# A change to a kernel

A Trainium2 kernel in Tile for eight cores. Each change is traced through the code before it is run; then its result is given, and at the end why.

## The inputs

From the reference program:

~~~python
kernel_name = 'mk_xattn_ffn_d1_seqx_r4_d2e700'
~~~

The reference program's inputs, by name, type and shape, before any split over the cores:

~~~text
x: bfloat16 [4, 512, 256]
ctx_1024: bfloat16 [4, 64, 256]
L0_xattn_Wq: bfloat16 [256, 256]
L0_xattn_bq: bfloat16 [256]
L0_xattn_Wk: bfloat16 [256, 256]
L0_xattn_bk: bfloat16 [256]
L0_xattn_Wv: bfloat16 [256, 256]
L0_xattn_bv: bfloat16 [256]
L0_xattn_We: bfloat16 [256, 256]
L0_xattn_be: bfloat16 [256]
L0_ffn_router_w: bfloat16 [256, 8]
L0_ffn_router_b: bfloat16 [8]
L0_ffn_expert_up: bfloat16 [8, 1024, 256]
L0_ffn_expert_down: bfloat16 [8, 256, 1024]
~~~

## The kernel

This version passes the check below.

~~~python
import contextlib
from concourse import mybir
from concourse import bass
from concourse.libnrt import PhysicalAddress, get_dma_mask_from_physical, logical_to_physical_core_id
ACT = mybir.ActivationFunctionType
ALU = mybir.AluOpType
AX = mybir.AxisListType
ET = mybir.EngineType
BF = mybir.dt.bfloat16
F32 = mybir.dt.float32
I32 = mybir.dt.int32
U32 = mybir.dt.uint32
def input_shard_spec():
    return {
        "x": (("core_a", "core_b"), "hbm", None),
        "ctx_1024": (("core_a", "core_b"), None, None),
        "L0_ffn_expert_up": (None, ("core_a", "core_b", "hbm"), None),
        "L0_ffn_expert_down": ("hbm", None, ("core_a", "core_b")),
    }
def kernel(tc, ins, outs):
    nc = tc.nc
    x = ins["x"]
    ctx = ins["ctx_1024"]
    pre = "L0_xattn_"
    out = outs[0]
    NE = 8
    with contextlib.ExitStack() as es:
        cp = es.enter_context(tc.sbuf_pool(name="consts", bufs=1))
        wp = es.enter_context(tc.sbuf_pool(name="weights", bufs=1))
        sp = es.enter_context(tc.sbuf_pool(name="work", bufs=1))
        hp = es.enter_context(tc.sbuf_pool(name="hid", bufs=5))
        pS = es.enter_context(tc.psum_pool(name="pS", bufs=2))
        pO = es.enter_context(tc.psum_pool(name="pO", bufs=1))
        pB = es.enter_context(tc.psum_pool(name="pB", bufs=2))
        es.enter_context(tc.manual_schedule(engines={ET.PE, ET.Activation, ET.DVE, ET.Pool, ET.SP}))
        def ps_s(shape, dt, name):
            return pS.tile(shape, dt, name=name, tag="s")
        def ps_o(i, shape, dt, name):
            return pO.tile(shape, dt, name=name, tag=f"o{i}")
        def ps_b(shape, dt, name):
            return pB.tile(shape, dt, name=name, tag="b")
        xt = sp.tile([128, 2, 256], BF, name="xt")
        ctx_sb = sp.tile([64, 256], BF, name="ctx_sb")
        wq = wp.tile([128, 2, 256], BF, name="wq")
        wk = wp.tile([128, 2, 256], BF, name="wk")
        wv = wp.tile([128, 2, 256], BF, name="wv")
        we = wp.tile([128, 2, 256], BF, name="we")
        rw = wp.tile([128, 2, 8], BF, name="rw")
        bia = cp.tile([128, 4, 256], BF, name="bia")
        rbb = cp.tile([128, 8], BF, name="rbb")
        def wview(n):
            return ins[n][:, :].rearrange("(k p) d -> p k d", p=128)
        nc.vector.memset(bia[:, 0:2], 0.0)
        nc.vector.memset(bia[:, 2:4], 0.0)
        def rview(n):
            return ins[n][:].rearrange("(o d) -> o d", o=1)
        def bview(n, w):
            return ins[n][:].rearrange("(o d) -> o d", o=1).to_broadcast([128, w])
        up_nat = wp.tile([128, NE, 256], BF, name="up_nat")
        dn_nat = wp.tile([128, 2, 4, 256], BF, name="dn_nat")
        nc.sync.dma_start(out=xt[:], in_=x[0].rearrange("(t p) d -> p t d", p=128))
        nc.scalar.dma_start(out=ctx_sb[:], in_=ctx[0])
        nc.scalar.preload_act_table_set("natural_log_exp_and_others")
        nc.sync.dma_start(out=wq[:], in_=wview(pre + "Wq"))
        nc.scalar.dma_start(out=wk[:], in_=wview(pre + "Wk"))
        nc.sync.dma_start(out=bia[0:1, 0, :], in_=rview(pre + "bq"))
        nc.scalar.dma_start(out=bia[0:1, 1, :], in_=rview(pre + "bk"))
        nc.sync.dma_start(out=up_nat[:], in_=ins["L0_ffn_expert_up"][:, :, :].rearrange("e f d -> f e d"))
        nc.sync.dma_start(out=wv[:], in_=wview(pre + "Wv"))
        nc.sync.dma_start(out=bia[0:1, 2, :], in_=rview(pre + "bv"))
        for k in range(2):
            nc.sync.dma_start(out=dn_nat[:, k], in_=ins["L0_ffn_expert_down"][:, k * 128:(k + 1) * 128, :].rearrange("e p f -> p e f"))
        nc.sync.dma_start(out=rw[:], in_=ins["L0_ffn_router_w"][:, :].rearrange("(k p) e -> p k e", p=128))
        nc.sync.dma_start(out=rbb[:], in_=bview("L0_ffn_router_b", 8))
        nc.sync.dma_start(out=we[:], in_=wview(pre + "We"))
        nc.sync.dma_start(out=bia[0:1, 3, :], in_=rview(pre + "be"))
        ident = cp.tile([128, 128], BF, name="ident")
        tri = cp.tile([128, 128], BF, name="tri")
        ones = cp.tile([128, 128], BF, name="ones")
        zer = cp.tile([128, 512], BF, name="zer")
        mask = cp.tile([128, 8, 64], BF, name="mask")
        sel = cp.tile([128, 4, 2, 64], BF, name="sel")
        iota256 = cp.tile([128, 256], BF, name="iota256")
        iota512 = cp.tile([128, 512], mybir.dt.int16, name="iota512")
        outTs = sp.tile([128, 2, 768], BF, name="outTs")
        o7 = sp.tile([128, 2, 256], BF, name="o7")
        iota8 = cp.tile([128, 4, 2], F32, name="iota8")
        eps = cp.tile([128, 1], F32, name="eps")
        zero8 = cp.tile([128, 8], F32, name="zero8")
        vbd = sp.tile([128, 8, 2, 17], BF, name="vbd")
        negm = sp.tile([128, 2, 2, 128], BF, name="negm")
        nc.vector.memset(eps[:], 1e-5)
        nc.vector.memset(vbd[:], 0.0)
        nc.vector.memset(vbd[0:64, :, 0, 16:17], 1.0)
        nc.vector.memset(vbd[64:128, :, 1, 16:17], 1.0)
        nc.vector.memset(negm[:], 0.0)
        nc.vector.memset(zero8[:], 0.0)
        nc.gpsimd.memset(ones[:], 1.0)
        nc.gpsimd.affine_select(out=ident[:], in_=ones[:], compare_op=ALU.is_equal, fill=0.0, base=0, pattern=[[-1, 128]], channel_multiplier=1)
        nc.gpsimd.memset(mask[:], 0.25)
        nc.gpsimd.affine_select(out=mask[:], in_=mask[:], compare_op=ALU.is_ge, fill=0.0, base=0, pattern=[[-16, 8], [0, 64]], channel_multiplier=1)
        nc.gpsimd.affine_select(out=mask[:], in_=mask[:], compare_op=ALU.is_ge, fill=0.0, base=15, pattern=[[16, 8], [0, 64]], channel_multiplier=-1)
        every = sp.tile([128, 2, 8, 256], BF, name="every")
        up_own = [wp.tile([128, 2, 2, 128], BF, name=f"up_own{g}") for g in range(4)]
        dn_own = [wp.tile([128, 2, 256], BF, name=f"dn_own{g}") for g in range(4)]
        up_all = [wp.tile([128, 8, 512], BF, name=f"up_all{g}") for g in range(4)]
        dn_all = [wp.tile([128, 8, 512], BF, name=f"dn_all{g}") for g in range(4)]
        cc = es.enter_context(tc.collective(
            replica_groups=[list(range(8))], sems=10,
            shared_outs=[t_[:] for t_ in up_all] + [t_[:] for t_ in dn_all] + [every[:]]))
        sem_i = [0]
        def bcast(dst, src):
            cs = cc.sems[sem_i[0]]
            sem_i[0] += 1
            inc = cc.remote_dma_broadcast_einops(dst, src, remote_sem=cs, repeat="R p f -> S p R f")
            cc.wait_inc(cs, inc, acquire=[dst])
        w_ps = {}
        def up_tp(g, pool=ps_s):
            tp = pool([128, 2, 2, 128], BF, f"tp_up{g}")
            for k in range(2):
                for e in range(2):
                    nc.tensor.transpose(tp[:, k, e, :], up_nat[:, g + 4 * e, k * 128:(k + 1) * 128], ident[:])
            w_ps["u", g] = tp
        def up_send(g, ev=nc.scalar.copy):
            ev(up_own[g][:], w_ps["u", g][:])
            bcast(up_all[g][:], up_own[g][:].rearrange("p k e f -> p (k e f)"))
        def dn_tp(g, pool=ps_s):
            tp = pool([128, 2, 256], BF, f"tp_dn{g}")
            for fh in range(2):
                for k in range(2):
                    nc.tensor.transpose(tp[:, fh, k * 128:(k + 1) * 128], dn_nat[:, k, g, fh * 128:(fh + 1) * 128], ident[:])
            w_ps["d", g] = tp
        def dn_send(g, ev=nc.scalar.copy):
            ev(dn_own[g][:], w_ps["d", g][:])
            bcast(dn_all[g][:], dn_own[g][:].rearrange("p h d -> p (h d)"))
        def up_w(e, k, f):
            return up_all[e // 2][:, f, (k * 2 + e % 2) * 128:(k * 2 + e % 2 + 1) * 128]
        def dn_w(e, f, d):
            o_ = (f % 2) * 256 + d * 128
            return dn_all[e // 2][:, (f // 2) * 2 + e % 2, o_:o_ + 128]
        warm_ps = ps_o(1, [128, 512], F32, "warm")
        def warm(n):
            for r in range(n):
                nc.tensor.matmul(warm_ps[:, 0:128], ones[:], ones[:], start=True, stop=True)
        warm(22)
        xn = sp.tile([128, 2, 256], BF, name="xn")
        xnT = sp.tile([128, 2, 2, 128], BF, name="xnT")
        qT = sp.tile([128, 2, 2, 128], BF, name="qT")
        st1 = sp.tile([128, 2, 6], F32, name="st1")
        mv1 = sp.tile([128, 2, 2], F32, name="mv1")
        rs1 = sp.tile([128, 2], F32, name="rs1")
        for t in range(2):
            nc.vector.bn_stats(out=st1[:, t, :], in_=xt[:, t, :])
            nc.vector.bn_aggr(out=mv1[:, t, :], in_=st1[:, t, :])
            nc.scalar.activation(rs1[:, t:t + 1], mv1[:, t, 1:2], ACT.Ln, bias=eps[:])
            nc.scalar.activation(rs1[:, t:t + 1], rs1[:, t:t + 1], ACT.Exp, scale=-0.5)
        for t in range(2):
            nc.vector.tensor_scalar(out=xn[:, t, :], in0=xt[:, t, :], scalar1=mv1[:, t, 0:1], scalar2=rs1[:, t:t + 1], op0=ALU.subtract, op1=ALU.mult)
        nc.gpsimd.memset(sel[:], 1.0)
        nc.gpsimd.affine_select(out=sel[:], in_=sel[:], compare_op=ALU.is_equal, fill=0.0, base=0, pattern=[[-2, 4], [-1, 2], [0, 64]], channel_multiplier=1)
        nc.gpsimd.affine_select(out=tri[:], in_=ones[:], compare_op=ALU.is_ge, fill=0.0, base=0, pattern=[[1, 128]], channel_multiplier=-1)
        nc.gpsimd.iota(iota8[:], pattern=[[1, 4], [4, 2]], base=0, channel_multiplier=0, allow_small_or_imprecise_dtypes=True)
        nc.gpsimd.iota(iota256[:], pattern=[[1, 256]], base=1, channel_multiplier=0, allow_small_or_imprecise_dtypes=True)
        ctxT = sp.tile([128, 2, 2, 64], BF, name="ctxT")
        tpc = ps_s([128, 2, 64], BF, "tp_ctx")
        for k in range(2):
            nc.tensor.transpose(tpc[:, k, :], ctx_sb[:, k * 128:(k + 1) * 128], ident[0:64, 0:64])
        nc.scalar.copy(ctxT[:], tpc[:].unsqueeze(2).to_broadcast([128, 2, 2, 64]))
        warm(9)
        for t in range(2):
            tp = ps_b([128, 2, 128], BF, "tp_x")
            for k in range(2):
                nc.tensor.transpose(tp[:, k, :], xn[:, t, k * 128:(k + 1) * 128], ident[:])
            nc.scalar.copy(xnT[:, t], tp[:])
            if t == 0:
                kps = ps_s([128, 2, 64], F32, "kps")
                for m in range(2):
                    for k in range(2):
                        nc.tensor.matmul(kps[:, m, :], wk[:, k, m * 128:(m + 1) * 128], ctxT[:, k, 0, :], start=(m == 0 and k == 0), stop=False, skip_group_check=True)
        qps = [ps_o(t, [128, 2, 128], F32, f"qps{t}") for t in range(2)]
        def q_main(t):
            for m in range(2):
                for k in range(2):
                    nc.tensor.matmul(qps[t][:, m, :], wq[:, k, m * 128:(m + 1) * 128], xnT[:, t, k, :], start=(m == 0 and k == 0), stop=False, skip_group_check=True)
        q_main(0)
        for m in range(2):
            nc.tensor.matmul(kps[:, m, :], bia[:, 1, m * 128:(m + 1) * 128], ones[:, 0:64], start=False, stop=True, skip_group_check=True)
        ksb = sp.tile([128, 2, 64], BF, name="ksb")
        nc.vector.tensor_copy(out=ksb[:], in_=kps[:])
        kbd = [sp.tile([128, 8, 64], BF, name=f"kbd{m}") for m in range(2)]
        for m in range(2):
            nc.vector.tensor_tensor(out=kbd[m][:], in0=ksb[:, m, :].unsqueeze(1).to_broadcast([128, 8, 64]), in1=mask[:], op=ALU.mult)
        for t in range(2):
            if t == 1:
                q_main(1)
            for m in range(2):
                nc.tensor.matmul(qps[t][:, m, :], bia[:, 0, m * 128:(m + 1) * 128], ones[:, 0:128], start=False, stop=True, skip_group_check=True)
            nc.scalar.copy(qT[:, :, t, :], qps[t][:])
        nmT = sp.tile([128, 2, 256], BF, name="nmT")
        STs = []
        def scores(g, t):
            S = ps_s([128, 8, 64], F32, f"S{g}{t}") if g == 0 else ps_o(t, [128, 8, 64], F32, f"S{g}{t}")
            nc.tensor.matmul(S[:].rearrange("p h s -> p (h s)"), qT[:, g, t, :], kbd[g][:].rearrange("p h s -> p (h s)"), start=True, stop=True)
            nc.vector.tensor_reduce(out=negm[:, t, g, 0:8], in_=S[:], axis=AX.X, op=ALU.max, negate=True)
        def st_first(g):
            ST = ps_b([128, 4, 256], F32, f"ST{g}")
            for jj in range(4):
                nc.tensor.matmul(ST[:, jj, :], kbd[g][:, 2 * jj:2 * jj + 2, :].rearrange("p h s -> p (h s)"),
                                 qT[:, g].rearrange("p t n -> p (t n)"), start=(jj % 2 == 0), stop=False, skip_group_check=True)
            STs.append(ST)
        def nm_transpose(g):
            tp = ps_s([128, 2, 128], BF, f"tp_m{g}")
            for t in range(2):
                nc.tensor.transpose(tp[:, t, :], negm[:, t, g, :], ident[:])
            if g == 0:
                nc.scalar.copy(nmT[:, g, :], tp[:].rearrange("p t n -> p (t n)"))
            else:
                nc.vector.tensor_copy(out=nmT[:, g, :], in_=tp[:].rearrange("p t n -> p (t n)"))
        eT = sp.tile([128, 8, 256], BF, name="eT")
        def st_second(g):
            for jj in range(4):
                nc.tensor.matmul(STs[g][:, jj, :], sel[:, jj].rearrange("p c s -> p (c s)"), nmT[:, g, :],
                                 start=False, stop=True, skip_group_check=True)
        def st_exp(g):
            for hf in range(2):
                nc.scalar.activation(eT[:, g * 4 + hf * 2:g * 4 + hf * 2 + 2, :], STs[g][:, hf * 2:hf * 2 + 2, :], ACT.Exp)
        scores(0, 0)
        up_tp(0, ps_b)
        up_send(0)
        scores(0, 1)
        scores(1, 0)
        scores(1, 1)
        vps = ps_b([128, 256], F32, "vps")
        for k in range(2):
            nc.tensor.matmul(vps[:], ctxT[:, k].rearrange("p c s -> p (c s)"), wv[:, k, :], start=(k == 0), stop=False)
        nc.tensor.matmul(vps[:], ones[:], bia[:, 2, :], start=False, stop=True)
        for c in range(2):
            nc.scalar.copy(vbd[c * 64:(c + 1) * 64, :, c, 0:16],
                           vps[c * 64:(c + 1) * 64, :].rearrange("p (j c d) -> p j c d", c=2, d=16)[:, :, c, :])
        st_first(0)
        nm_transpose(0)
        dn_tp(0)
        st_second(0)
        dn_send(0)
        st_exp(0)
        st_first(1)
        nc.gpsimd.iota(iota512[:], pattern=[[1, 512]], base=0, channel_multiplier=0, allow_small_or_imprecise_dtypes=True)
        nc.gpsimd.memset(zer[:], 0.0)
        nc.gpsimd.memset(outTs[:, :, 0:512], 0.0)
        nc.gpsimd.memset(o7[:], 0.0)
        nm_transpose(1)
        csum = ps_s([128, 8], F32, "csum")
        for k in range(2):
            nc.tensor.matmul(csum[:], ones[:], rw[:, k, :], start=(k == 0), stop=(k == 1))
        rwc = sp.tile([128, 2, 8], F32, name="rwc")
        rwh = sp.tile([128, 2, 8], BF, name="rwh")
        rwl = sp.tile([128, 2, 8], BF, name="rwl")
        nc.vector.scalar_tensor_tensor(out=rwc[:], in0=csum[:].unsqueeze(1).to_broadcast([128, 2, 8]), scalar=-1.0 / 256.0, in1=rw[:], op0=ALU.mult, op1=ALU.add)
        nc.vector.tensor_copy(out=rwh[:], in_=rwc[:])
        nc.vector.tensor_tensor(out=rwl[:], in0=rwc[:], in1=rwh[:], op=ALU.subtract)
        st_second(1)
        st_exp(1)
        x2l = sp.tile([128, 256], BF, name="x2l")
        x2 = sp.tile([128, 2, 256], F32, name="x2")
        x2b = sp.tile([128, 2, 256], BF, name="x2b")
        xn2 = sp.tile([128, 2, 256], BF, name="xn2")
        x2T = sp.tile([128, 2, 2, 128], BF, name="x2T")
        oTs = sp.tile([128, 2, 2, 128], BF, name="oTs")
        def attn_av(g):
            ops = ps_o(g, [128, 2, 4, 2, 17], F32, f"ops{g}")
            for t in range(2):
                for jj in range(4):
                    j = g * 4 + jj
                    nc.tensor.matmul(ops[:, t, jj].rearrange("p c d -> p (c d)"), eT[:, j, t * 128:(t + 1) * 128],
                                     vbd[:, j].rearrange("p c d -> p (c d)"), start=(t == 0 and jj == 0), stop=True, skip_group_check=True)
            rc = sp.tile([128, 16], F32, name=f"rc{g}")
            o = sp.tile([128, 16, 16], BF, name=f"o{g}")
            opv = ops.rearrange("p t j c d -> p (t j c) d")
            nc.vector.reciprocal(rc[:], opv[:, :, 16])
            nc.vector.tensor_tensor(out=o[:], in0=opv[:, :, 0:16], in1=rc[:].unsqueeze(2).to_broadcast([128, 16, 16]), op=ALU.mult)
            return o
        def attn_ot(g, tp, o):
            for t in range(2):
                nc.tensor.transpose(tp[:, t, :], o[:, t * 8:(t + 1) * 8, :].rearrange("p h d -> p (h d)"), ident[:])
            nc.vector.tensor_copy(out=oTs[:, g], in_=tp[:])
        def attn_we(g):
            for t in range(2):
                nc.tensor.matmul(aps[t][:], oTs[:, g, t, :], we[:, g, :], start=False, stop=(g == 1), skip_group_check=True)
        o_0 = attn_av(0)
        up_tp(1)
        aps = [None, None]
        for t in range(2):
            aps[t] = ps_b([128, 256], F32, f"aps{t}")
        attn_ot(0, ps_s([128, 2, 128], BF, "tp_o0"), o_0)
        up_send(1, nc.vector.tensor_copy)
        for t in range(2):
            nc.tensor.matmul(aps[t][:], ident[:], xt[:, t, :], start=True, stop=False, skip_group_check=True)
            nc.tensor.matmul(aps[t][:], ones[:], bia[:, 3, :], start=False, stop=False, skip_group_check=True)
        attn_we(0)
        o_1 = attn_av(1)
        dn_tp(1)
        dn_send(1)
        up_tp(2)
        up_send(2)
        attn_ot(1, ps_o(0, [128, 2, 128], BF, "tp_o1"), o_1)
        attn_we(1)
        oT_ps = [None, None]
        def zero_oT(i):
            oT_ps[i] = ps_o(i, [128, 2, 256], F32, f"oT_ps{i}")
            nc.tensor.matmul(oT_ps[i][:].rearrange("p d n -> p (d n)"), zer[:, 0:128], zer[:], start=True, stop=True)
        def rezero(i, n):
            for r in range(n):
                nc.tensor.matmul(oT_ps[i][:, r % 2, :], zer[:, 0:128], zer[:, 0:256], start=True, stop=True)
        st2 = sp.tile([128, 2, 6], F32, name="st2")
        mv2 = sp.tile([128, 2, 2], F32, name="mv2")
        rs2 = sp.tile([128, 2], F32, name="rs2")
        zero_oT(1)
        rezero(1, 2)
        nc.vector.bn_stats(out=st2[:, 0, :], in_=aps[0][:])
        nc.scalar.copy(x2b[:, 1, :], aps[1][:])
        nc.scalar.copy(x2b[:, 0, :], aps[0][:])
        nc.vector.bn_aggr(out=mv2[:, 0, :], in_=st2[:, 0, :])
        nc.vector.bn_stats(out=st2[:, 1, :], in_=aps[1][:])
        nc.vector.bn_aggr(out=mv2[:, 1, :], in_=st2[:, 1, :])
        for t in range(2):
            nc.scalar.activation(rs2[:, t:t + 1], mv2[:, t, 1:2], ACT.Ln, bias=eps[:])
            nc.scalar.activation(rs2[:, t:t + 1], rs2[:, t:t + 1], ACT.Exp, scale=-0.5)
        for t in (1, 0):
            tp = ps_s([128, 2, 128], BF, "tp_x2")
            for k in range(2):
                nc.tensor.transpose(tp[:, k, :], x2b[:, t, k * 128:(k + 1) * 128], ident[:])
            nc.vector.tensor_copy(out=x2T[:, t], in_=tp[:])
        for t in range(2):
            nc.scalar.copy(x2[:, t, :], aps[t][:])
        nc.gpsimd.tensor_tensor(out=x2l[:], in0=x2[:, 1, :], in1=x2b[:, 1, :], op=ALU.subtract)
        def make_xn2(t):
            nc.vector.tensor_scalar(out=xn2[:, t, :], in0=x2b[:, t, :], scalar1=mv2[:, t, 0:1], scalar2=rs2[:, t:t + 1], op0=ALU.subtract, op1=ALU.mult)
        make_xn2(0)
        rezero(1, 4)
        lps = ps_s([128, 2, 8], F32, "lps")
        for t in range(2):
            for k in range(2):
                for w_ in (rwh, rwl):
                    nc.tensor.matmul(lps[:, t, :], x2T[:, t, k, :], w_[:, k, :], start=(t == 0 and k == 0 and w_ is rwh), stop=(k == 1 and w_ is rwl), skip_group_check=True)
        lg = sp.tile([128, 2, 8], F32, name="lg")
        for t in range(2):
            nc.vector.scalar_tensor_tensor(out=lg[:, t, :], in0=lps[:, t, :], scalar=rs2[:, t:t + 1], in1=rbb[:], op0=ALU.mult, op1=ALU.add)
        mx = sp.tile([128, 2, 8], F32, name="mx")
        mi = sp.tile([128, 2, 8], U32, name="mi")
        for t in range(2):
            nc.vector.max(out=mx[:, t, :], in_=lg[:, t, :])
        for t in range(2):
            nc.vector.max_index(out=mi[:, t, :], in_max=mx[:, t, :], in_values=lg[:, t, :])
        nmx = sp.tile([128, 2], F32, name="nmx")
        nc.vector.tensor_scalar(out=nmx[:], in0=mx[:, :, 0], scalar1=-1.0, scalar2=None, op0=ALU.mult)
        rezero(1, 8)
        oh = sp.tile([128, 2, 2, 8], F32, name="oh")
        nc.vector.tensor_tensor(out=oh[:].rearrange("p t k e -> p t k e"),
                                in0=iota8[:].rearrange("p l h -> p (l h)").unsqueeze(1).unsqueeze(1).to_broadcast([128, 2, 2, 8]),
                                in1=mi[:, :, 0:2].unsqueeze(3).to_broadcast([128, 2, 2, 8]), op=ALU.is_equal)
        M = sp.tile([128, 2, 8], BF, name="M")
        nc.vector.tensor_tensor(out=M[:], in0=oh[:, :, 0, :], in1=oh[:, :, 1, :], op=ALU.add)
        make_xn2(1)
        ex = sp.tile([128, 2, 8], F32, name="ex")
        for t in range(2):
            nc.scalar.activation(ex[:, t, :], mx[:, t, :], ACT.Exp, bias=nmx[:, t:t + 1])
        nc.scalar.preload_act_table(ACT.Gelu)
        rps = ps_s([128, 3, 8], F32, "rps")
        nc.tensor.matmul(rps[:, 2, :], ones[:], M[:, 0, :], start=True, stop=False, skip_group_check=True)
        nc.tensor.matmul(rps[:, 2, :], ones[:], M[:, 1, :], start=False, stop=True, skip_group_check=True)
        nc.tensor.matmul(rps[:, 0, :], tri[:], M[:, 0, :], start=False, stop=True, skip_group_check=True)
        nc.tensor.matmul(rps[:, 1, :], tri[:], M[:, 1, :], start=False, stop=False, skip_group_check=True)
        nc.tensor.matmul(rps[:, 1, :], ones[:], M[:, 0, :], start=False, stop=True, skip_group_check=True)
        ci = sp.tile([128, 16], I32, name="ci")
        cnt, ofi = ci[:, 0:8], ci[:, 8:16]
        nc.vector.tensor_scalar(out=cnt, in0=rps[:, 2, :], scalar1=1.0, scalar2=None, op0=ALU.max)
        rk = sp.tile([128, 2, 8], F32, name="rk")
        nc.vector.tensor_tensor(out=rk[:], in0=rps[:, 0:2, :], in1=M[:], op=ALU.mult)
        P = sp.tile([128, 2, NE, 256], BF, name="P")
        tp_w = ps_o(0, [128, 2, 512], BF, "tp_w")
        dn_tp(2, lambda *a: tp_w[:, 0].rearrange("p (a b) -> p a b", a=2))
        up_tp(3, lambda *a: tp_w[:, 1].rearrange("p (a b c) -> p a b c", a=2, b=2))
        rezero(1, 2)
        def build_P(e, ts=(0, 1)):
            for t in ts:
                nc.vector.tensor_scalar(out=P[:, t, e, :], in0=iota256[:], scalar1=rk[:, t, e:e + 1], scalar2=None, op0=ALU.is_equal)
        build_P(0)
        why = "counts are at least 1 and at most 256 by construction"
        _, cnt_pe = nc.values_load_multi_w_load_instructions(ci[0:1, 0:8], engines=[ET.PE], min_val=1, max_val=256, skip_runtime_bounds_check_because=why)
        _, cnt_ac = nc.values_load_multi_w_load_instructions(ci[0:1, 0:8], engines=[ET.Activation], min_val=1, max_val=256, skip_runtime_bounds_check_because=why)
        incl = sp.tile([128, 8], F32, name="incl")
        offs = sp.tile([128, 8], F32, name="offs")
        cf = sp.tile([128, 8], F32, name="cf")
        dn_send(2, nc.vector.tensor_copy)
        nc.vector.tensor_copy(out=cf[:], in_=rps[:, 2, :])
        build_P(1)
        nc.vector.tensor_tensor_scan(out=incl[:], data0=cf[:], data1=zero8[:], initial=0.0, op0=ALU.add, op1=ALU.add)
        build_P(2)
        nc.vector.tensor_tensor(out=offs[:], in0=incl[:], in1=cf[:], op=ALU.subtract)
        nc.vector.memset(offs[:, NE - 1:NE], 512.0)
        sm = sp.tile([128, 2], F32, name="sm")
        wt = sp.tile([128, 2, 2], F32, name="wt")
        nc.vector.tensor_reduce(out=sm[:], in_=ex[:], axis=AX.X, op=ALU.add)
        nc.vector.tensor_copy(out=ofi, in_=offs[:])
        build_P(3, (0,))
        nc.vector.reciprocal(sm[:], sm[:])
        posm = sp.tile([128, 2, 8], F32, name="posm")
        nc.vector.scalar_tensor_tensor(out=posm[:], in0=rk[:], scalar=-1.0, in1=offs[:].unsqueeze(1).to_broadcast([128, 2, 8]), op0=ALU.add, op1=ALU.add)
        nc.vector.tensor_tensor(out=wt[:], in0=ex[:, :, 0:2], in1=sm[:].unsqueeze(2).to_broadcast([128, 2, 2]), op=ALU.mult)
        build_P(3, (1,))
        pos = sp.tile([128, 2, 2], F32, name="pos")
        pj = sp.tile([128, 2, 2, 8], F32, name="pj")
        nc.vector.tensor_tensor(out=pj[:], in0=oh[:], in1=posm[:].unsqueeze(2).to_broadcast([128, 2, 2, 8]), op=ALU.mult)
        build_P(4, (0,))
        nc.vector.tensor_reduce(out=pos[:], in_=pj[:], axis=AX.X, op=ALU.add)
        w7k = sp.tile([128, 2, 2], F32, name="w7k")
        w7 = sp.tile([128, 2], F32, name="w7")
        nc.vector.tensor_tensor(out=w7k[:], in0=wt[:], in1=oh[:, :, :, NE - 1], op=ALU.mult)
        build_P(4, (1,))
        nc.vector.tensor_reduce(out=w7[:], in_=w7k[:], axis=AX.X, op=ALU.add)
        why = why_off = "offsets are partial sums of counts that total 512"
        _, off_dv = nc.values_load_multi_w_load_instructions(ci[0:1, 8:16], engines=[ET.DVE], min_val=0, max_val=512, skip_runtime_bounds_check_because=why)
        off_ac = []
        dv7 = nc.vector.shape_register(0)
        def load_cnt_dv():
            _, cnt_dv = nc.values_load_multi_w_load_instructions(ci[0:1, 7:8], engines=[ET.DVE], min_val=1, max_val=256, skip_runtime_bounds_check_because="counts are at least 1 and at most 256 by construction")
            nc.vector.move_shape([dv7], [[(1, cnt_dv[0]), (256, 2)]])
        def load_off_ac():
            off_ac.extend(nc.values_load_multi_w_load_instructions(ci[0:1, 8:16], engines=[ET.Activation], min_val=0, max_val=512, skip_runtime_bounds_check_because=why_off)[1])
        Pw2 = sp.tile([128, 2, 2, 512], BF, name="Pw2")
        Pw = sp.tile([128, 2, 512], BF, name="Pw")
        Pw7 = sp.tile([128, 2, 256], BF, name="Pw7")
        PwT = sp.tile([128, 6, 256], BF, name="PwT")
        pe_sr, ac2, ac4 = {}, {}, {}
        xg, hid = {}, {}
        def gather(e):
            pe_sr[e] = nc.tensor.shape_register(e)
            nc.tensor.move_shape([pe_sr[e]], [[(1, cnt_pe[e])]])
            ac2[e] = nc.scalar.shape_register(2 * e)
            ac4[e] = nc.scalar.shape_register(2 * e + 1)
            nc.scalar.move_shape([ac2[e], ac4[e]], [[(1, cnt_ac[e]), (256, 2)], [(1, cnt_ac[e]), (256, 4)]])
            gps = ps_s([128, 2, 256], F32, "gps")
            for d in range(2):
                for t in range(2):
                    nc.tensor.matmul(gps[:, d, :].shape_from_register(pe_sr[e]), xn2[:, t, d * 128:(d + 1) * 128],
                                     P[:, t, e, :].shape_from_register(pe_sr[e]), start=(t == 0), stop=(t == 1))
            xg[e] = sp.tile([128, 2, 256], BF, name=f"xg{e}")
            nc.scalar.activation(xg[e][:].shape_from_register(ac2[e]), gps[:].shape_from_register(ac2[e]), ACT.Copy)
            hid[e] = hp.tile([128, 8, 256], BF, name="h")
        def up(e, hf):
            ups = ps_b([128, 4, 256], F32, "ups")
            for f4 in range(4):
                f = hf * 4 + f4
                for k in range(2):
                    nc.tensor.matmul(ups[:, f4, :].shape_from_register(pe_sr[e]), up_w(e, k, f),
                                     xg[e][:, k, :].shape_from_register(pe_sr[e]), start=(k == 0), stop=(k == 1))
            nc.scalar.activation(hid[e][:, hf * 4:hf * 4 + 4, :].shape_from_register(ac4[e]), ups[:].shape_from_register(ac4[e]), ACT.Gelu)
        def down(e, hf):
            o_ = oT_ps[e % 2]
            for d in range(2):
                for f in range(hf * 4, hf * 4 + 4):
                    nc.tensor.matmul(o_[:, d, :].shape_from_register(pe_sr[e]), dn_w(e, f, d),
                                     hid[e][:, f, :].shape_from_register(pe_sr[e]), start=(f == 0 and d == 0), stop=(f == 7), skip_group_check=True)
            if hf == 1:
                if e == NE - 1:
                    nc.vector.tensor_copy(out=o7[:].shape_from_register(dv7), in_=o_[:].shape_from_register(dv7))
                elif e % 2 == 0:
                    nc.vector.tensor_copy(out=outTs[:, :, bass.ds(off_dv[e], 256)], in_=o_[:])
                else:
                    nc.scalar.copy(outTs[:, :, bass.ds(off_ac[e], 256)], o_[:])
        def pw_build(t):
            for k in range(2):
                nc.vector.tensor_scalar(out=Pw2[:, t, k, :], in0=iota512[:], scalar1=pos[:, t, k:k + 1], scalar2=wt[:, t, k:k + 1], op0=ALU.is_equal, op1=ALU.mult)
            nc.vector.tensor_tensor(out=Pw[:, t, :], in0=Pw2[:, t, 0, :], in1=Pw2[:, t, 1, :], op=ALU.add)
        def pw7_build():
            for t in range(2):
                nc.vector.tensor_scalar(out=Pw7[:, t, :], in0=iota256[:], scalar1=rk[:, t, 7:8], scalar2=w7[:, t:t + 1], op0=ALU.is_equal, op1=ALU.mult)
        def pw_transpose(s2):
            tp = ps_s([128, 2, 256], BF, "tp_p")
            for s in range(2):
                for t in range(2):
                    nc.tensor.transpose(tp[:, s, t * 128:(t + 1) * 128], Pw[:, t, (s2 * 2 + s) * 128:(s2 * 2 + s + 1) * 128], ident[:])
            nc.vector.tensor_copy(out=PwT[:, s2 * 2:s2 * 2 + 2, :], in_=tp[:])
        def pw7_transpose():
            tp = ps_s([128, 2, 256], BF, "tp_p7")
            for s in range(2):
                for t in range(2):
                    nc.tensor.transpose(tp[:, s, t * 128:(t + 1) * 128], Pw7[:, t, s * 128:(s + 1) * 128], ident[:])
            nc.vector.tensor_copy(out=PwT[:, 4:6, :], in_=tp[:])
        gather(0)
        up_send(3)
        up(0, 0)
        gather(1)
        up(0, 1)
        zero_oT(0)
        load_off_ac()
        gather(2)
        for e in range(NE - 2):
            up(e + 1, 0)
            down(e, 0)
            up(e + 1, 1)
            down(e, 1)
            if e + 5 < NE:
                build_P(e + 5)
            if e + 3 < NE:
                gather(e + 3)
            if e == 0:
                dn_tp(3)
                dn_send(3, nc.vector.tensor_copy)
            if e in (1, 2):
                pw_build(e - 1)
            if e == 3:
                pw7_build()
            if e in (4, 5):
                pw_transpose(e - 4)
        load_cnt_dv()
        up(7, 0)
        pw7_transpose()
        down(6, 0)
        down(6, 1)
        up(7, 1)
        down(7, 0)
        oS = sp.tile([128, 6, 256], BF, name="oS")
        yps = [ps_b([128, 256], F32, f"yps{t}") for t in (1, 0)][::-1]
        nc.tensor.matmul(yps[1][:], ident[:], x2b[:, 1, :], start=True, stop=False)
        nc.tensor.matmul(yps[1][:], ident[:], x2l[:], start=False, stop=False)
        yo = sp.tile([128, 2, 256], BF, name="yo")
        def combine(s, t):
            nc.tensor.matmul(yps[t][:], PwT[:, s, t * 128:(t + 1) * 128], oS[:, s, :], start=(s == 0 and t == 0), stop=(s == 5))
        for s2 in range(2):
            tp = ps_s([128, 2, 256], BF, "tp_s")
            for s in range(2):
                for d in range(2):
                    nc.tensor.transpose(tp[:, s, d * 128:(d + 1) * 128], outTs[:, d, (s2 * 2 + s) * 128:(s2 * 2 + s + 1) * 128], ident[:])
            if s2 == 0:
                nc.vector.tensor_copy(out=oS[:, 0:2, :], in_=tp[:])
            else:
                nc.scalar.copy(oS[:, 2:4, :], tp[:])
        down(7, 1)
        for s in range(4):
            combine(s, 0)
        tp7 = [ps_o(s, [128, 256], BF, f"tp_7{s}") for s in range(2)]
        for s in range(2):
            for d in range(2):
                nc.tensor.transpose(tp7[s][:, d * 128:(d + 1) * 128], o7[:, d, s * 128:(s + 1) * 128], ident[:])
        nc.vector.tensor_copy(out=oS[:, 4, :], in_=tp7[0][:])
        nc.scalar.copy(oS[:, 5, :], tp7[1][:])
        for s in range(4):
            combine(s, 1)
        for t in range(2):
            combine(4, t)
            combine(5, t)
        nc.vector.tensor_tensor(out=yo[:, 0, :], in0=yps[0][:], in1=x2[:, 0, :], op=ALU.add)
        nc.scalar.copy(yo[:, 1, :], yps[1][:])
        of = out[:, :, :].rearrange("b l d -> (b l) d").rearrange("(r t p) d -> t p r d", r=8, p=128)
        for arm in tc.SwitchCoreId([ET.Pool, ET.SP], n=256):
            rank = arm.logical % 8
            phys = [logical_to_physical_core_id(arm.logical - rank + r, arm.node_id_4, trn_type="TRN2") for r in range(8)]
            masks = [get_dma_mask_from_physical(p_, phys[0]) for p_ in phys]
            dst = PhysicalAddress.from_phys(phys[0])
            for t in range(2):
                cc.remote_dma(every[:, t, rank], yo[:, t, :], remote_sem=cc.sems[8 + t],
                              pid=dst.pnc, routing_id=dst.rid, dma_engine_mask=masks[rank])
                if rank == 0:
                    cc.wait_inc(cc.sems[8 + t], sum(m.bit_count() for m in masks), acquire=[every[:, t]])
            if rank == 0:
                for t in range(2):
                    nc.sync.dma_start(out=of[t], in_=every[:, t])
~~~

## The check

Each version is built for the chip and then run in the instruction-level simulator with its race detector on. The run must end, and the outputs must be finite and agree with the reference within bounds. A version can fail by a data race, a semaphore race, a deadlock, NaN or inf, wrong values, a read of memory that it has not written, or a refusal by the build. The simulator fills memory that was never written with NaN and refuses most reads of bytes that still belong to an earlier tile. Tile gives a tile its slot at its first write; tiles of one tag take their slots in the order in which the code first writes them, while other ready work may be reordered; a deadlock over slots is found when the kernel is built.

## Change 1, to the kernel above

~~~diff
--- before.py
+++ after.py
@@ -63,8 +63,6 @@
         nc.scalar.preload_act_table_set("natural_log_exp_and_others")
         nc.sync.dma_start(out=wq[:], in_=wview(pre + "Wq"))
         nc.scalar.dma_start(out=wk[:], in_=wview(pre + "Wk"))
-        nc.sync.dma_start(out=bia[0:1, 0, :], in_=rview(pre + "bq"))
-        nc.scalar.dma_start(out=bia[0:1, 1, :], in_=rview(pre + "bk"))
         nc.sync.dma_start(out=up_nat[:], in_=ins["L0_ffn_expert_up"][:, :, :].rearrange("e f d -> f e d"))
         nc.sync.dma_start(out=wv[:], in_=wview(pre + "Wv"))
         nc.sync.dma_start(out=bia[0:1, 2, :], in_=rview(pre + "bv"))
@@ -97,6 +95,8 @@
         nc.vector.memset(zero8[:], 0.0)
         nc.gpsimd.memset(ones[:], 1.0)
         nc.gpsimd.affine_select(out=ident[:], in_=ones[:], compare_op=ALU.is_equal, fill=0.0, base=0, pattern=[[-1, 128]], channel_multiplier=1)
+        nc.gpsimd.dma_start(out=bia[0:1, 1, :], in_=rview(pre + "bk"))
+        nc.gpsimd.dma_start(out=bia[0:1, 0, :], in_=rview(pre + "bq"))
         nc.gpsimd.memset(mask[:], 0.25)
         nc.gpsimd.affine_select(out=mask[:], in_=mask[:], compare_op=ALU.is_ge, fill=0.0, base=0, pattern=[[-16, 8], [0, 64]], channel_multiplier=1)
         nc.gpsimd.affine_select(out=mask[:], in_=mask[:], compare_op=ALU.is_ge, fill=0.0, base=15, pattern=[[16, 8], [0, 64]], channel_multiplier=-1)
@@ -224,8 +224,8 @@
         def st_exp(g):
             for hf in range(2):
                 nc.scalar.activation(eT[:, g * 4 + hf * 2:g * 4 + hf * 2 + 2, :], STs[g][:, hf * 2:hf * 2 + 2, :], ACT.Exp)
+        up_tp(0, ps_b)
         scores(0, 0)
-        up_tp(0, ps_b)
         up_send(0)
         scores(0, 1)
         scores(1, 0)
@@ -261,11 +261,11 @@
         st_second(1)
         st_exp(1)
         x2l = sp.tile([128, 256], BF, name="x2l")
+        x2b = sp.tile([128, 256], BF, name="x2b")
         x2 = sp.tile([128, 2, 256], F32, name="x2")
-        x2b = sp.tile([128, 2, 256], BF, name="x2b")
         xn2 = sp.tile([128, 2, 256], BF, name="xn2")
-        x2T = sp.tile([128, 2, 2, 128], BF, name="x2T")
-        oTs = sp.tile([128, 2, 2, 128], BF, name="oTs")
+        x2T = sp.tile([128, 2, 256], BF, name="x2T")
+        oTs = sp.tile([128, 2, 256], BF, name="oTs")
         def attn_av(g):
             ops = ps_o(g, [128, 2, 4, 2, 17], F32, f"ops{g}")
             for t in range(2):
@@ -282,22 +282,28 @@
         def attn_ot(g, tp, o):
             for t in range(2):
                 nc.tensor.transpose(tp[:, t, :], o[:, t * 8:(t + 1) * 8, :].rearrange("p h d -> p (h d)"), ident[:])
-            nc.vector.tensor_copy(out=oTs[:, g], in_=tp[:])
+            nc.vector.tensor_copy(out=oTs[:, g, :], in_=tp[:].rearrange("p t n -> p (t n)"))
         def attn_we(g):
             for t in range(2):
-                nc.tensor.matmul(aps[t][:], oTs[:, g, t, :], we[:, g, :], start=False, stop=(g == 1), skip_group_check=True)
+                nc.tensor.matmul(aps[:, t, 0:256], oTs[:, g, t * 128:(t + 1) * 128], we[:, g, :], start=False, stop=(g == 1), skip_group_check=True)
+            for d in range(2):
+                nc.tensor.matmul(xTp[:, d, 0:256], we[:, g, d * 128:(d + 1) * 128], oTs[:, g, :], start=False, stop=(g == 1), skip_group_check=True)
         o_0 = attn_av(0)
         up_tp(1)
-        aps = [None, None]
-        for t in range(2):
-            aps[t] = ps_b([128, 256], F32, f"aps{t}")
         attn_ot(0, ps_s([128, 2, 128], BF, "tp_o0"), o_0)
-        up_send(1, nc.vector.tensor_copy)
-        for t in range(2):
-            nc.tensor.matmul(aps[t][:], ident[:], xt[:, t, :], start=True, stop=False, skip_group_check=True)
-            nc.tensor.matmul(aps[t][:], ones[:], bia[:, 3, :], start=False, stop=False, skip_group_check=True)
+        up_send(1)
+        o_1 = attn_av(1)
+        aps = ps_b([128, 2, 512], F32, "aps")
+        xTp = ps_b([128, 2, 512], F32, "xTp")
+        for t in range(2):
+            nc.tensor.matmul(aps[:, t, 0:256], ident[:], xt[:, t, :], start=True, stop=False, skip_group_check=True)
+            nc.tensor.matmul(aps[:, t, 0:256], ones[:], bia[:, 3, :], start=False, stop=False, skip_group_check=True)
+        for d in range(2):
+            for t in range(2):
+                nc.tensor.matmul(xTp[:, d, t * 128:(t + 1) * 128], xt[:, t, d * 128:(d + 1) * 128], ident[:], start=(t == 0), stop=False, skip_group_check=True)
+            for t in range(2):
+                nc.tensor.matmul(xTp[:, d, t * 128:(t + 1) * 128], bia[:, 3, d * 128:(d + 1) * 128], ones[:], start=False, stop=False, skip_group_check=True)
         attn_we(0)
-        o_1 = attn_av(1)
         dn_tp(1)
         dn_send(1)
         up_tp(2)
@@ -314,37 +320,35 @@
         st2 = sp.tile([128, 2, 6], F32, name="st2")
         mv2 = sp.tile([128, 2, 2], F32, name="mv2")
         rs2 = sp.tile([128, 2], F32, name="rs2")
+        dn_tp(2)
         zero_oT(1)
-        rezero(1, 2)
-        nc.vector.bn_stats(out=st2[:, 0, :], in_=aps[0][:])
-        nc.scalar.copy(x2b[:, 1, :], aps[1][:])
-        nc.scalar.copy(x2b[:, 0, :], aps[0][:])
-        nc.vector.bn_aggr(out=mv2[:, 0, :], in_=st2[:, 0, :])
-        nc.vector.bn_stats(out=st2[:, 1, :], in_=aps[1][:])
-        nc.vector.bn_aggr(out=mv2[:, 1, :], in_=st2[:, 1, :])
-        for t in range(2):
-            nc.scalar.activation(rs2[:, t:t + 1], mv2[:, t, 1:2], ACT.Ln, bias=eps[:])
-            nc.scalar.activation(rs2[:, t:t + 1], rs2[:, t:t + 1], ACT.Exp, scale=-0.5)
-        for t in (1, 0):
-            tp = ps_s([128, 2, 128], BF, "tp_x2")
-            for k in range(2):
-                nc.tensor.transpose(tp[:, k, :], x2b[:, t, k * 128:(k + 1) * 128], ident[:])
-            nc.vector.tensor_copy(out=x2T[:, t], in_=tp[:])
-        for t in range(2):
-            nc.scalar.copy(x2[:, t, :], aps[t][:])
-        nc.gpsimd.tensor_tensor(out=x2l[:], in0=x2[:, 1, :], in1=x2b[:, 1, :], op=ALU.subtract)
-        def make_xn2(t):
-            nc.vector.tensor_scalar(out=xn2[:, t, :], in0=x2b[:, t, :], scalar1=mv2[:, t, 0:1], scalar2=rs2[:, t:t + 1], op0=ALU.subtract, op1=ALU.mult)
-        make_xn2(0)
         rezero(1, 4)
+        for t in range(2):
+            nc.vector.bn_stats(out=st2[:, t, :], in_=aps[:, t, 0:256])
+        for t in range(2):
+            nc.vector.bn_aggr(out=mv2[:, t, :], in_=st2[:, t, :])
+        for d in range(2):
+            nc.scalar.copy(x2T[:, d, :], xTp[:, d, 0:256])
+        dn_send(2)
+        nc.scalar.activation(rs2[:], mv2[:, :, 1], ACT.Ln, bias=eps[:])
+        nc.scalar.activation(rs2[:], rs2[:], ACT.Exp, scale=-0.5)
         lps = ps_s([128, 2, 8], F32, "lps")
         for t in range(2):
             for k in range(2):
                 for w_ in (rwh, rwl):
-                    nc.tensor.matmul(lps[:, t, :], x2T[:, t, k, :], w_[:, k, :], start=(t == 0 and k == 0 and w_ is rwh), stop=(k == 1 and w_ is rwl), skip_group_check=True)
+                    nc.tensor.matmul(lps[:, t, :], x2T[:, k, t * 128:(t + 1) * 128], w_[:, k, :], start=(t == 0 and k == 0 and w_ is rwh), stop=(k == 1 and w_ is rwl), skip_group_check=True)
+        l1 = sp.tile([128, 2, 8], F32, name="l1")
         lg = sp.tile([128, 2, 8], F32, name="lg")
-        for t in range(2):
-            nc.vector.scalar_tensor_tensor(out=lg[:, t, :], in0=lps[:, t, :], scalar=rs2[:, t:t + 1], in1=rbb[:], op0=ALU.mult, op1=ALU.add)
+        nmr = sp.tile([128, 2], F32, name="nmr")
+        nc.vector.tensor_tensor(out=l1[:], in0=lps[:], in1=rs2[:].unsqueeze(2).to_broadcast([128, 2, 8]), op=ALU.mult)
+        nc.vector.scalar_tensor_tensor(out=nmr[:], in0=mv2[:, :, 0], scalar=-1.0, in1=rs2[:], op0=ALU.mult, op1=ALU.mult)
+        nc.vector.tensor_tensor(out=lg[:], in0=l1[:], in1=rbb[:].unsqueeze(1).to_broadcast([128, 2, 8]), op=ALU.add)
+        for t in range(2):
+            nc.scalar.activation(xn2[:, t, :], aps[:, t, 0:256], ACT.Identity, scale=rs2[:, t:t + 1], bias=nmr[:, t:t + 1])
+        nc.scalar.copy(x2[:], aps[:, :, 0:256])
+        nc.scalar.preload_act_table(ACT.Gelu)
+        nc.gpsimd.tensor_copy(out=x2b[:], in_=x2[:, 1, :])
+        nc.gpsimd.tensor_tensor(out=x2l[:], in0=x2[:, 1, :], in1=x2b[:], op=ALU.subtract)
         mx = sp.tile([128, 2, 8], F32, name="mx")
         mi = sp.tile([128, 2, 8], U32, name="mi")
         for t in range(2):
@@ -352,7 +356,7 @@
         for t in range(2):
             nc.vector.max_index(out=mi[:, t, :], in_max=mx[:, t, :], in_values=lg[:, t, :])
         nmx = sp.tile([128, 2], F32, name="nmx")
-        nc.vector.tensor_scalar(out=nmx[:], in0=mx[:, :, 0], scalar1=-1.0, scalar2=None, op0=ALU.mult)
+        nc.vector.tensor_scalar(out=nmx[:], in0=mx[:, :, 0], scalar1=-0.5, scalar2=None, op0=ALU.mult)
         rezero(1, 8)
         oh = sp.tile([128, 2, 2, 8], F32, name="oh")
         nc.vector.tensor_tensor(out=oh[:].rearrange("p t k e -> p t k e"),
@@ -360,11 +364,19 @@
                                 in1=mi[:, :, 0:2].unsqueeze(3).to_broadcast([128, 2, 2, 8]), op=ALU.is_equal)
         M = sp.tile([128, 2, 8], BF, name="M")
         nc.vector.tensor_tensor(out=M[:], in0=oh[:, :, 0, :], in1=oh[:, :, 1, :], op=ALU.add)
-        make_xn2(1)
         ex = sp.tile([128, 2, 8], F32, name="ex")
-        for t in range(2):
-            nc.scalar.activation(ex[:, t, :], mx[:, t, :], ACT.Exp, bias=nmx[:, t:t + 1])
-        nc.scalar.preload_act_table(ACT.Gelu)
+        th = sp.tile([128, 2, 8], F32, name="th")
+        def softmax_exp():
+            for t in range(2):
+                nc.scalar.activation(th[:, t, :], mx[:, t, :], ACT.Tanh, scale=0.5, bias=nmx[:, t:t + 1])
+            nc.vector.tensor_scalar(out=exd[:], in0=th[:], scalar1=-1.0, scalar2=1.0, op0=ALU.mult, op1=ALU.add)
+            nc.vector.reciprocal(exd[:], exd[:])
+            nc.vector.scalar_tensor_tensor(out=ex[:], in0=th[:], scalar=1.0, in1=exd[:], op0=ALU.add, op1=ALU.mult)
+            nc.vector.tensor_reduce(out=sm[:], in_=ex[:], axis=AX.X, op=ALU.add)
+            nc.vector.reciprocal(sm[:], sm[:])
+            nc.vector.tensor_tensor(out=wt[:], in0=ex[:, :, 0:2], in1=sm[:].unsqueeze(2).to_broadcast([128, 2, 2]), op=ALU.mult)
+            nc.vector.tensor_tensor(out=w7k[:], in0=wt[:], in1=oh[:, :, :, NE - 1], op=ALU.mult)
+            nc.vector.tensor_reduce(out=w7[:], in_=w7k[:], axis=AX.X, op=ALU.add)
         rps = ps_s([128, 3, 8], F32, "rps")
         nc.tensor.matmul(rps[:, 2, :], ones[:], M[:, 0, :], start=True, stop=False, skip_group_check=True)
         nc.tensor.matmul(rps[:, 2, :], ones[:], M[:, 1, :], start=False, stop=True, skip_group_check=True)
@@ -377,9 +389,7 @@
         rk = sp.tile([128, 2, 8], F32, name="rk")
         nc.vector.tensor_tensor(out=rk[:], in0=rps[:, 0:2, :], in1=M[:], op=ALU.mult)
         P = sp.tile([128, 2, NE, 256], BF, name="P")
-        tp_w = ps_o(0, [128, 2, 512], BF, "tp_w")
-        dn_tp(2, lambda *a: tp_w[:, 0].rearrange("p (a b) -> p a b", a=2))
-        up_tp(3, lambda *a: tp_w[:, 1].rearrange("p (a b c) -> p a b c", a=2, b=2))
+        up_tp(3, lambda *a: ps_o(0, *a))
         rezero(1, 2)
         def build_P(e, ts=(0, 1)):
             for t in ts:
@@ -391,33 +401,28 @@
         incl = sp.tile([128, 8], F32, name="incl")
         offs = sp.tile([128, 8], F32, name="offs")
         cf = sp.tile([128, 8], F32, name="cf")
-        dn_send(2, nc.vector.tensor_copy)
         nc.vector.tensor_copy(out=cf[:], in_=rps[:, 2, :])
         build_P(1)
         nc.vector.tensor_tensor_scan(out=incl[:], data0=cf[:], data1=zero8[:], initial=0.0, op0=ALU.add, op1=ALU.add)
         build_P(2)
         nc.vector.tensor_tensor(out=offs[:], in0=incl[:], in1=cf[:], op=ALU.subtract)
         nc.vector.memset(offs[:, NE - 1:NE], 512.0)
-        sm = sp.tile([128, 2], F32, name="sm")
-        wt = sp.tile([128, 2, 2], F32, name="wt")
-        nc.vector.tensor_reduce(out=sm[:], in_=ex[:], axis=AX.X, op=ALU.add)
         nc.vector.tensor_copy(out=ofi, in_=offs[:])
         build_P(3, (0,))
-        nc.vector.reciprocal(sm[:], sm[:])
         posm = sp.tile([128, 2, 8], F32, name="posm")
         nc.vector.scalar_tensor_tensor(out=posm[:], in0=rk[:], scalar=-1.0, in1=offs[:].unsqueeze(1).to_broadcast([128, 2, 8]), op0=ALU.add, op1=ALU.add)
-        nc.vector.tensor_tensor(out=wt[:], in0=ex[:, :, 0:2], in1=sm[:].unsqueeze(2).to_broadcast([128, 2, 2]), op=ALU.mult)
         build_P(3, (1,))
         pos = sp.tile([128, 2, 2], F32, name="pos")
         pj = sp.tile([128, 2, 2, 8], F32, name="pj")
         nc.vector.tensor_tensor(out=pj[:], in0=oh[:], in1=posm[:].unsqueeze(2).to_broadcast([128, 2, 2, 8]), op=ALU.mult)
         build_P(4, (0,))
         nc.vector.tensor_reduce(out=pos[:], in_=pj[:], axis=AX.X, op=ALU.add)
+        build_P(4, (1,))
+        sm = sp.tile([128, 2], F32, name="sm")
+        wt = sp.tile([128, 2, 2], F32, name="wt")
         w7k = sp.tile([128, 2, 2], F32, name="w7k")
         w7 = sp.tile([128, 2], F32, name="w7")
-        nc.vector.tensor_tensor(out=w7k[:], in0=wt[:], in1=oh[:, :, :, NE - 1], op=ALU.mult)
-        build_P(4, (1,))
-        nc.vector.tensor_reduce(out=w7[:], in_=w7k[:], axis=AX.X, op=ALU.add)
+        exd = sp.tile([128, 2, 8], F32, name="exd")
         why = why_off = "offsets are partial sums of counts that total 512"
         _, off_dv = nc.values_load_multi_w_load_instructions(ci[0:1, 8:16], engines=[ET.DVE], min_val=0, max_val=512, skip_runtime_bounds_check_because=why)
         off_ac = []
@@ -492,6 +497,7 @@
         up(0, 0)
         gather(1)
         up(0, 1)
+        softmax_exp()
         zero_oT(0)
         load_off_ac()
         gather(2)
@@ -522,7 +528,7 @@
         down(7, 0)
         oS = sp.tile([128, 6, 256], BF, name="oS")
         yps = [ps_b([128, 256], F32, f"yps{t}") for t in (1, 0)][::-1]
-        nc.tensor.matmul(yps[1][:], ident[:], x2b[:, 1, :], start=True, stop=False)
+        nc.tensor.matmul(yps[1][:], ident[:], x2b[:], start=True, stop=False)
         nc.tensor.matmul(yps[1][:], ident[:], x2l[:], start=False, stop=False)
         yo = sp.tile([128, 2, 256], BF, name="yo")
         def combine(s, t):
~~~

### Trace

1. Hunks in order.
 - `bq` and `bk` loads leave the SP and ACT queues and become `nc.gpsimd.dma_start` after the `ident` select (`bia` rows 1 and 0).
 - `up_tp(0, ps_b)` moves before `scores(0, 0)` (tags b, s).
 - `x2b` becomes [128,256]; `x2T` and `oTs` become [128,2,256].
 - `attn_ot` and `attn_we` are reindexed; `attn_we` also accumulates a transposed product into `xTp`.
 - `aps` and `xTp` become [128,2,512] F32 tiles of tag b; `attn_av(1)` moves ahead of them; `up_send(1)` evacuates on ACT.
 - `dn_tp(2)`/`dn_send(2)` move earlier, with tag s and ACT. The `tp_x2` transposes go. `x2T` comes from `xTp`, `xn2` from an ACT Identity, `x2b` from Pool. New tiles are `l1`, `nmr`.
 - `nmx` scale becomes -0.5. `softmax_exp()` uses Tanh, with new `th`, `exd`; it is called after `up(0, 1)`.
 - `tp_w` goes; `up_tp(3)` takes tag o0 itself.
 - `sm`, `wt`, `w7k`, `w7`, `exd` are declared later; the first `yps[1]` matmul reads `x2b[:]`.

2. Bias loads. `nc.vector.memset(bia[:, 0:2], 0.0)` is written earlier in the code, and Tile orders the Pool DMA after it by the write-after-write on `bia`. The readers are the `kps` and `qps` bias matmuls, far below. The Pool waits only for a DVE memset without inputs, so no cycle arises. The same `rview` source went through SP before; the Trainium skill says a cast needs GpSimd, so moving to GpSimd cannot lose legality on that ground. Closed.

3. PSUM space. Tag s: largest tile 2 KiB, two bufs, 2 banks. Tags o0 and o1: 2 KiB each, 2 banks. Tag b: `ST` and `ups` are 4×256×4 = 4096 B, two bufs, 4 banks. The sum is 8 banks. `aps` and `xTp` are 2×512×4 = 4096 B, the same as `ups`. The total stays at 8.

4. Tag b by hand. The first writes are tp_x (slot 0), tp_x (1), tp_up0 (0), vps (1), ST0 (0), ST1 (1), aps (0), xTp (1), ups (1), ups (0). Does any wait on something later?
 - tp_up0 needs the first `xnT` copy, which is earlier ACT work. Its move before `scores(0, 0)` changes only the PE order against tag s.
 - ST0 needs `up_send(0)`'s ACT copy, which is emitted before it.
 - aps needs `st_exp(0)`, xTp needs `st_exp(1)`; both precede on ACT and their PE sources precede on PE.
 - The first ups needs the `x2T` copies from xTp; the second needs the last aps reader, `nc.scalar.copy(x2[:], aps[:, :, 0:256])`. Both are on ACT before the first Gelu.
 No cycle.

5. Tag s. The order around the change is tp_m1, csum, tp_up1, tp_o0, tp_dn1, tp_up2, tp_dn2, lps, rps, gps0, gps1. tp_dn1 needs tp_up1's copy (now ACT, after `st_exp(1)`). tp_up2 needs the DVE copy to `oTs[:, 0]`. tp_dn2 needs `dn_send(1)`'s copy on ACT, emitted before it. lps needs `up_send(2)`. rps needs `dn_send(2)`'s ACT copy, which sits after the `x2T` copies; those need `attn_we(1)`, which is before rps on PE. gps0 needs the `l1` read of lps. gps1 needs `cnt`, `rk` and `cf` to be read from rps; all three are on DVE before. Closed.

6. Tags o0 and o1. o0 goes S10, ops0, tp_o1, tp_up3, oT_ps0. tp_up3 needs the `oTs[:, 1]` copy. `zero_oT(0)` needs `up_send(3)`, emitted right after `gather(0)`. The lambda passes `(shape, dt, name)` into `ps_o(0, *a)`, which fits its signature. o1 goes S11, ops1, oT_ps1; `zero_oT(1)` waits for the DVE product into `o_1`. Moving `attn_av(1)` forward makes PE wait for `st_exp(1)`, which waits for no later PE work.

7. Written bits in `aps` and `xTp`. Each row of 512 F32 is exactly one bank, so `aps[:, t]` and `xTp[:, d]` sit in separate banks. `aps`: `start=True` on the xt matmul for each t, then accumulation. `xTp`, d=0: t=0 has start=True, writes columns 0:128 and clears the bank's bits; t=1 has start=False on columns 128:256, where bits are clear, so it overwrites. This is the rule the Trainium skill's PSUM page states: without `first_mm`, a clear bit means overwrite. The bias matmuls then add on both halves and `attn_we` adds over 0:256. For d=1, start clears the other bank only. The partial sums of d=0 survive.

8. Values of xTp. lhsT = `xt[:, t, d*128:...]` is [tokens, d] and rhs = ident, so the output is xt transposed. lhsT = `bia[:, 3, d...]` has only row 0 nonzero (the memset of rows 2:4 plus the `be` DMA), and ones gives be[d] in each column. lhsT = `we[:, g, d...]` and rhs = `oTs[:, g, :]` ([c, 256]) give (o We) transposed. `oTs[:, g, :]` is filled from tp flattened t-major, so column t*128+n is token n of tile t; the `aps` matmul slices the same way. `x2T[:, k, t*128:...]` is [d of k, tokens], which matches `rwh[:, k]`. Correct.

9. Statistics. bn_stats on `aps[:, t, 0:256]` gives 6 values, bn_aggr 2. `mv2[:, :, 1]` is [128,2] and `rs2[:]` is [128,2], so the merged Ln/Exp compute var^-0.5 for both t. `l1 = lps*rs2`, `lg = l1 + rbb`: same formula as before, with only one PSUM input, as the skill's PSUM page demands of VectorE. `nmr = mean*(-1)*rs2`; Identity with scale rs2 and bias nmr gives (x-mean)*rs2. Both scale and bias are [128,1] slices in SBUF, allowed for ACTIVATE.

10. Bank sharing of DVE and ACT. DVE reads `aps`; ACT first reads `aps` for xn2, which depends on `nmr`, which follows both bn_aggr on DVE. ACT's `x2T` copies touch xTp, which lies in other banks. `rezero(1, …)` writes o1. No collision.

11. x2 and x2b. ACT writes `x2`, Pool writes `x2b[:]` from `x2[:, 1, :]`, then `x2l` from both; all are SBUF, so Pool's PSUM ban is not touched. Could the Pool read its own x2b too early? Each partition is served by the same core for both instructions, and Tile tracks the dependence anyway. Remaining readers of `x2b` are this subtract and the `yps[1]` matmul, both reindexed. `x2[:, 0]` is read by the final add. `make_xn2` has no call left.

12. Softmax. th = tanh(0.5·mx − 0.5·mx0) with z = mx − mx0 ≤ 0. exd = 1 − th lies in [1, 2), its reciprocal is finite, and ex = (1+th)/(1−th) = e^z. The top entry gives th = 0, ex = 1, so sm ≥ 1 before the reciprocal. No NaN. For very negative z, ex tends to 0; absolute cancellation error is tiny next to the top weight of 1.

13. Names and order. `exd`, `sm`, `wt`, `w7k`, `w7` are assigned before `softmax_exp()` is called after `up(0, 1)`. First reads: `pw_build(0)` at e = 1 reads wt, `pw7_build` at e = 3 reads w7; both come later. DVE blocks on Tanh, behind `up(0, 1)`'s Gelu on ACT. That Gelu needs P[0] and P[1] (built before) and up_all0; nothing emitted on DVE after softmax. `build_P(5)` and `dn_send(3)` come after, and their consumers also come later. No cycle.

14. Table set. The Gelu preload now precedes Tanh. If Tanh is outside that set, the skill says the back end puts a load before each activation needing one; at worst time is lost. Whether the builder objects is not printed.

15. Collective sends. The order remains up0, dn0, up1, dn1, up2, dn2, up3, dn3, so `sem_i` maps as before and `cc.sems[8 + t]` is untouched. `dn_own[2]` is written by ACT before its broadcast. SBUF: x2b shrinks by 512 B, while th, exd, l1 (64 B each) and nmr (8 B) add 200 B; no growth of note.

16. Forecast. No fault was found. The riskiest new access is the `xTp` accumulation with start only at t == 0; it closes on `start=(t == 0)` with one bank per d. A residual doubt is the Tanh after the Gelu preload and the Pool-issued bias loads. The version is expected to pass.

Verdict before the run: it passes the check (chance of passing: 88 in 100).

### Result

The version passed the check.

## Why change 1 passed

A near version read memory that it had not written, or went out of bounds:

~~~text
concourse.bass_interp.WorkerFailure: Worker process crashed during simulation: 3 (exit code 1), 4 (exit code 1), 5 (exit code 1)
Worker 3 raised RuntimeError: Attempt to read data for sbuf tensor th_519 (id: 86) accessed memory that's uninitialized
(The other workers' errors are in this exception's `raised`, and on stderr.)
~~~

From that version to this one:

~~~diff
--- before.py
+++ after.py
@@ -370,4 +370,12 @@
             for t in range(2):
                 nc.scalar.activation(th[:, t, :], mx[:, t, :], ACT.Tanh, scale=0.5, bias=nmx[:, t:t + 1])
+            nc.vector.tensor_scalar(out=exd[:], in0=th[:], scalar1=-1.0, scalar2=1.0, op0=ALU.mult, op1=ALU.add)
+            nc.vector.reciprocal(exd[:], exd[:])
+            nc.vector.scalar_tensor_tensor(out=ex[:], in0=th[:], scalar=1.0, in1=exd[:], op0=ALU.add, op1=ALU.mult)
+            nc.vector.tensor_reduce(out=sm[:], in_=ex[:], axis=AX.X, op=ALU.add)
+            nc.vector.reciprocal(sm[:], sm[:])
+            nc.vector.tensor_tensor(out=wt[:], in0=ex[:, :, 0:2], in1=sm[:].unsqueeze(2).to_broadcast([128, 2, 2]), op=ALU.mult)
+            nc.vector.tensor_tensor(out=w7k[:], in0=wt[:], in1=oh[:, :, :, NE - 1], op=ALU.mult)
+            nc.vector.tensor_reduce(out=w7[:], in_=w7k[:], axis=AX.X, op=ALU.add)
         rps = ps_s([128, 3, 8], F32, "rps")
         nc.tensor.matmul(rps[:, 2, :], ones[:], M[:, 0, :], start=True, stop=False, skip_group_check=True)
@@ -416,12 +424,4 @@
         w7 = sp.tile([128, 2], F32, name="w7")
         exd = sp.tile([128, 2, 8], F32, name="exd")
-        nc.vector.tensor_scalar(out=exd[:], in0=th[:], scalar1=-1.0, scalar2=1.0, op0=ALU.mult, op1=ALU.add)
-        nc.vector.reciprocal(exd[:], exd[:])
-        nc.vector.scalar_tensor_tensor(out=ex[:], in0=th[:], scalar=1.0, in1=exd[:], op0=ALU.add, op1=ALU.mult)
-        nc.vector.tensor_reduce(out=sm[:], in_=ex[:], axis=AX.X, op=ALU.add)
-        nc.vector.reciprocal(sm[:], sm[:])
-        nc.vector.tensor_tensor(out=wt[:], in0=ex[:, :, 0:2], in1=sm[:].unsqueeze(2).to_broadcast([128, 2, 2]), op=ALU.mult)
-        nc.vector.tensor_tensor(out=w7k[:], in0=wt[:], in1=oh[:, :, :, NE - 1], op=ALU.mult)
-        nc.vector.tensor_reduce(out=w7[:], in_=w7k[:], axis=AX.X, op=ALU.add)
         why = why_off = "offsets are partial sums of counts that total 512"
         _, off_dv = nc.values_load_multi_w_load_instructions(ci[0:1, 8:16], engines=[ET.DVE], min_val=0, max_val=512, skip_runtime_bounds_check_because=why)
~~~

The break was at `th`, the tile that the message names. It is written only by the Tanh lines in `softmax_exp()`, which is called after `up(0, 1)`. In this version the reader `nc.vector.tensor_scalar(out=exd[:], in0=th[:], ...)` and the seven DVE lines after it stand in the same function, below the Tanh loop. Calling it therefore emits writer before reader, and Tile derives a read-after-write wait between ACT and DVE.

In the near version the function ended after Tanh. The eight DVE lines stood beside `exd = sp.tile(...)`, before `off_dv` is loaded, and so far above the call. When `exd` was emitted, `th` had no earlier writer for Tile to order against, and the run stopped with "th_519 ... accessed memory that's uninitialized". A later Tanh cannot repair a read already emitted ahead of it.

The names `exd`, `sm`, `wt`, `w7k` and `w7` are assigned before the call, and outside the helper `wt` and `w7` are first read later, by `pw_build(0)` at e = 1 and `pw7_build()` at e = 3. The rule comes from the message and the code: a read must be emitted after its writer. Before the change `ex` came from `ACT.Exp`, emitted ahead of the sum.

The trace in hindsight. The forecast was right. Step 13 decided it, by placing the call `softmax_exp()` after the tile declarations and before `pw_build` and `pw7_build`; it does not say that Tanh writes `th` above the `exd` read, the very order the near version lacked. Step 16 instead ranks the `xTp` accumulation as the riskiest access. Two details are false, and neither bears on the result: step 2 says that the `rview` source went through SP before, but only `bq` did, while `bk` was loaded with `nc.scalar.dma_start`; and step 13 calls `pw_build(0)` the first read of `wt`, which the `w7k` line inside `softmax_exp()` reads earlier. Step 7 holds: `start=(t == 0)` clears one bank per d. Step 14 rested on table-set contents and builder behaviour that are not printed; the run settles that the Tanh after `preload_act_table(ACT.Gelu)` builds and simulates, and that the Pool-issued bias loads pass. Neither is shown on a chip.

To carry over. When a computation is moved into a helper called later, check that every consumer of the tile the helper writes is emitted after the call, not left at the old place beside the declarations.
